# A change to a kernel

A Trainium2 kernel in raw Bass. Each change is traced through the code before it is run; then its result is given, and at the end why.

## The inputs

From the reference program:

~~~python
kernel_name = 'mk_conv_attn_hybrid_d2_conv_nchw256_r2_53d833'
~~~

The reference program's inputs, by name, type and shape:

~~~text
x: float32 [4, 128, 32, 32]
L0_conv_theta_w: float32 [64, 128]
L0_conv_phi_w: float32 [64, 128]
L0_conv_proj_w: float32 [128, 128]
L1_attn_Wk: float32 [128, 128]
L1_attn_bk: float32 [128]
L1_attn_Wq: float32 [128, 128]
L1_attn_bq: float32 [128]
L1_attn_Wv: float32 [128, 128]
L1_attn_bv: float32 [128]
L1_ffn_Wg: float32 [128, 8]
L1_ffn_bg: float32 [8]
L1_ffn_W1: float32 [8, 128, 512]
L1_ffn_b1: float32 [8, 512]
L1_ffn_W2: float32 [8, 512, 128]
L1_ffn_b2: float32 [8, 128]
~~~

## The kernel

This version passes the check below. Parts that the changes do not touch are left out, as marked.

~~~python
import math
from contextlib import ExitStack
import concourse.bass as bass
from concourse import mybir
F32 = mybir.dt.float32
F16 = mybir.dt.float16
BF16 = mybir.dt.bfloat16
I32 = mybir.dt.int32
U32 = mybir.dt.uint32
ALU = mybir.AluOpType
ACT = mybir.ActivationFunctionType
AX = mybir.AxisListType
P = 128
B = 4
S = 1024
T = S // P
TT = B * T
PAIRS = T // 2
UNITS = 2 * B
# ... lines 20 to 23 left out
HALF = 512
VW = P + 1
# ... lines 26 to 28 left out
E = 8
HID = 512
HC = HID // P
TR = 2 * P
CAP = TT * P + TR
# ... lines 34 to 40 left out
ROW = 2 * P + 4
PADS = E + E
IN_BUFS = 8
Y_BUFS = 24
def build(nc, x, theta_w, phi_w, proj_w, Wk, bk, Wq, bq, Wv, bv, Wg, bg, W1, b1, W2, b2, out):
    ds = bass.ds
    with ExitStack() as ctx:
# ... lines 48 to 51 left out
        def sem(name):
            return ctx.enter_context(nc.semaphore(name))
        X = sb("X", [P, B, S], F32)
        X16 = sb("X16", [P, 2, S], F16)
        X16h, X16l = (X16[:, j] for j in range(2))
        TOK = sb("TOK", [P, TT, P], F32)
        ZZ = sb("ZZ", [P, TT, ROW], F16)
        ZN = ZZ[:, :, 2 * P:ROW].bitcast(I32)
        QK = sb("QK", [P, 3, 4, S], F16)
        QH, QL, KH, KL = (QK[:, :, j, :] for j in range(4))
        VH = sb("VH", [P, 4, T, VW], F16)
        VL = sb("VL", [P, 4, T, P], F16)
        EH = sb("EH", [P, 2, T, S], F16)
        EL = sb("EL", [P, 2, T, S], F16)
        E32 = sb("E32", [P, 2, S], F32)
        mx = sb("mx", [P, T], F32)
# ... lines 68 to 79 left out
        svec = sb("svec", [P, 2], F32)
# ... lines 81 to 104 left out
        picked = sb("picked", [P, E, T], F16)
        tri = sb("tri", [P, P], F16)
# ... lines 107 to 118 left out
        padid = sb("padid", [P, PADS, 2, 2], I32)
        zer = sb("zer", [P, 2, 2 * P], F16)
        EH0, EH1 = (EH[:, j].rearrange("p a b -> p (a b)") for j in range(2))
        EL0, EL1 = (EL[:, j].rearrange("p a b -> p (a b)") for j in range(2))
# ... lines 123 to 139 left out
        tabi = sb("tabi", [P, 2, FIRST + SECOND + REST], I32)
        padrow = sb("padrow", [P, E], I32)
        ones16f = sb("ones16f", [P, 2 * E], F32)
        W1H = sb("W1H", [P, E * HID], F16)
# ... lines 144 to 150 stand in the diff
        zT = EH0[:, IN_BUFS * 2 * ROW:IN_BUFS * 2 * ROW + 4 * TR].rearrange("p (b h r) -> p b h r", b=2, h=2)
        hh, hl = (EH1[:, at:at + 2 * HC * TR].rearrange("p (b r) -> p b r", b=2)
                  for at in (4 * TR, 4 * TR + 2 * HC * TR))
        y32 = [t.bitcast(F32)[:, TR * b:TR * (b + 1)].rearrange("p (q c) -> p q c", q=2)
               for t in (EL0, QK0[:, 8 * S:]) for b in range(t.shape[1] // (2 * TR))]
        yid = sb("yid", [P, Y_BUFS, 2], U32)
        VL0 = VL[:].rearrange("p a t c -> p (a t c)")
        half = EL1.shape[1] // 2
        yin = [t.bitcast(F32).rearrange("p (t s c) -> p t s c", t=T, s=2)
               for t in (EL1[:, 0:half], EL1[:, half:], VL0, EH0[:, half:])]
        zbuf = nc.dram_tensor("zbuf", [E * CAP + E * TR, ROW], F16, kind="Internal").ap()
        ybuf = nc.dram_tensor("ybuf", [2 * TT * P + PADS * TR, P], F32, kind="Internal").ap()
        SC = ps("SC", [P, 2, HALF])
        MX = ps("MX", [P, S])
        PV = ps("PV", [P, 2, HALF])
# ... lines 166 to 171 stand in the diff
        const_ready = sem("const_ready")
        zero_ready = sem("zero_ready")
        preset = sem("preset")
        vecs = sem("vecs")
        augmented = sem("augmented")
        aug_full = sem("aug_full")
# ... lines 178 to 183 stand in the diff
        w_hi = sem("w_hi")
        w_ready = sem("w_ready")
        x_hi = sem("x_hi")
        x_lo = sem("x_lo")
        mx_full = sem("mx_full")
        mx_free = sem("mx_free")
# ... lines 190 to 211 left out
        iotas = sem("iotas")
        tri_zero = sem("tri_zero")
        wexp_in = sem("wexp_in")
        wexp_scaled = sem("wexp_scaled")
        wexp_lo = sem("wexp_lo")
# ... lines 217 to 231 left out
        pad_static = sem("pad_static")
# ... lines 233 to 254 left out
        def slot(u):
            return (0, 2, 1)[u % 3]
# ... lines 257 to 289 left out
        def rows_half(h):
            return MX[:, h * HALF:(h + 1) * HALF].bitcast(F16)
        def rank_sums(c):
            return PR[:, 1, T * E:3 * T * E] if c < 2 else MX[:, HALF:HALF + 2 * E * T]
# ... lines 294 to 300 left out
        def second_half(g, p):
            if isinstance(g, int) and g == PAIRS * UNITS - 1:
                return g * 4 + p + 3
            return g * 4 + (p + 5)
        def late_pair(u, a, i):
            if isinstance(i, int) and i == 0:
# ... lines 307 to 310 left out
        def load_experts(engine, registers, j):
            n = len(registers)
            engine.load(registers, tabi[0:1, 1, ds(j, n)])
# ... lines 314 to 317 left out
        def _(sp):
# ... lines 319 to 321 left out
            for b in range(B):
                sp.dma_start(X[:, b, :], x[b]).then_inc(x_in[b], 16)
            for j, (w, bias) in enumerate(((Wq, bq), (Wk, bk), (Wv, bv))):
                sp.dma_start(W32[:, 2 + j, :], w).then_inc(b_in, 16)
# ... lines 326 to 365 stand in the diff
                sp.dma_start(rows_[:, :, 0:2 * P], zer[:]).then_inc(pad_done, 16)
                sp.dma_start(rows_[:, :, 2 * P:ROW], padid[:, e].bitcast(F16)).then_inc(pad_done, 16)
            def load_tile(j):
# ... lines 369 to 371 left out
                r = sp.value_load(tabi[0:1, 0, j:j + 1], min_val=0, max_val=(E * CAP + E * TR) // TR - 1)
                sp.dma_start(tin[:, b], zbuf[ds(r * TR, TR), :].rearrange("(q p) r -> p q r", q=2)) \
                    .then_inc(tin_full[b], 16)
            H = T // 2
            def load_outputs(k, first, n):
                y_rows = ybuf[2 * P * first:2 * P * (first + n), :].rearrange("(t p s) c -> p t s c", p=P, s=2)
                t = first % T
                sp.dma_start(yin[first // T][:, t:t + n], y_rows).then_inc(y_in[k], 16)
            def store(k):
                sp.wait_ge(o_ready, k + 1)
                c = slice(k % 2 * HALF, (k % 2 + 1) * HALF)
                sp.dma_start(out[k // 2][:, c], X[:, k // 2, c]).then_inc(out_done, 16)
# ... lines 384 to 388 left out
            sp.wait_ge(pad_static, 16 * 2 * E)
# ... lines 390 to 415 left out
        def _(pool):
# ... lines 417 to 423 left out
            iot(ZN[:, :, 0], [[2 * P, TT]], base=0, channel_multiplier=2).then_inc(iotas, 1)
            nc.gpsimd.memset(padid[:, :, :, 1], 2 * E).then_inc(iotas, 1)
            iot(padid[:, :, :, 0], [[TR, PADS], [P, 2]], base=2 * TT * P - 1, channel_multiplier=1) \
                .then_inc(iotas, 1)
            nc.gpsimd.memset(zer[:], 0.0).then_inc(iotas, 1)
            kw = dict(channel_multiplier=0, allow_small_or_imprecise_dtypes=True)
            iot(iota_e[:], [[1, E], [0, T]], base=0, **kw).then_inc(iotas, 1)
            iot(tile_ends[:], [[TR, MT]], base=0, **kw).then_inc(iotas, 1)
            iot(iotaj[:], [[1, REST]], base=0, **kw).then_inc(iotas, 1)
            iot(ecap[:], [[CAP, E]], base=0, **kw).then_inc(iotas, 1)
            iot(ecapt[:], [[CT, E]], base=0, **kw).then_inc(iotas, 1)
            iot(start[:], [[CAP, E]], base=0, **kw).then_inc(iotas, 1)
            nc.gpsimd.memset(restart[:], 1.0).then_inc(iotas, 1)
            nc.gpsimd.memset(ones16f[:], 1.0).then_inc(iotas, 1)
            nc.gpsimd.memset(tri[:], 1.0).then_inc(tri_zero, 1)
            pool.wait_ge(tri_zero, 1)
            pool.wait_ge(iotas, 12)
            nc.gpsimd.affine_select(out=tri[:], in_=tri[:], compare_op=ALU.is_gt, fill=0.0, base=0,
                                    pattern=[[1, P]], channel_multiplier=-1).then_inc(iotas, 1)
            nc.gpsimd.memset(restart[:, :, 0:1], 0.0).then_inc(iotas, 1)
# ... lines 444 to 450 left out
            pool.wait_ge(pick_zero, 1)
            for r in (0, 32):
                k = slice(r, r + E)
# ... lines 454 to 459 stand in the diff
                    nc.gpsimd.indirect_dma_start(
                        out=zbuf, out_offset=bass.IndirectOffsetOnAxis(ap=posi[:, q, t:t + 1], axis=0),
                        in_=ZZ[:, t, :], in_offset=None).then_inc(scattered[t // T], 16)
            IN_UNIT = 4
            for s in STEPS:
                u, a, _, _ = roles(s)
                before = pair_before(s)
                if s >= UNITS or (u is None and a is None and before is None):
                    continue
                def normalise(a_, i):
                    n = i + (PAIRS * a_ + 1)
                    t = ds(i * 2 + T * (a_ % B), 2)
                    k = ds(i * 2, 2)
                    def wide(r, first=0):
                        return r.unsqueeze(2).to_broadcast([P, 2, P - first])
                    pool.wait_ge(mv_ready, 2 * i + (T * a_ + 2))
                    nc.gpsimd.tensor_tensor(ZC[:], TOK[:, t, :], wide(mv[:, a_ % 2, k, 0]), ALU.subtract) \
# ... lines 477 to 481 left out
                def split_last(i):
                    pool.wait_ge(z_ready, i + 1)
                    t = T * (a % B) + 2 * i
                    nc.gpsimd.tensor_tensor(ZZ[:, t:t + 2, P + 1:2 * P], (Z, ZC)[i % 2][:, :, 1:P], ZZ[:, t:t + 2, 1:P],
                                            ALU.subtract).then_inc(z_split, 1)
                def split(a_, i):
                    pool.wait_ge(zh_ready, i + (PAIRS * a_ + 1))
                    t = ds(i * 2 + T * (a_ % B), 2)
                    nc.gpsimd.tensor_tensor(ZZ[:, t, P + 1:2 * P], Z[:, :, 1:P], ZZ[:, t, 1:P], ALU.subtract) \
                        .then_inc(z_split, 1)
                def e_low(w, i):
                    pool.wait_ge(sc_free, second_half(i + PAIRS * w, 1) + 2)
                    c = slice(HALF, S)
                    nc.gpsimd.tensor_tensor(EL[:, w % 2, ds(i * 2, 2), c], E32h[1], EH[:, w % 2, ds(i * 2, 2), c],
                                            ALU.subtract).then_inc(e32_free[1], 1)
                def pair(i, before):
                    if before is not None:
                        normalise(*before)
                        split(*before)
                    late = late_pair(u, a, i)
# ... lines 502 to 530 stand in the diff
                                pool.wait_ge(rows_ready, 1)
                                scatter(0, 2)
                            pair(i, (a, i - 1))
                        scatter(2, 2)
# ... lines 535 to 542 stand in the diff
                        scatter(IN_UNIT * (i + 1), IN_UNIT)
                        split_last(i)
            for b in range(1, B):
                pool.wait_ge(rows_ready, b + 1)
# ... lines 547 to 557 left out
        def _(pe):
            def mm(o, w, r, start, stop):
                return nc.tensor.matmul(o, w, r, start=start, stop=stop)
# ... lines 561 to 564 left out
            for s in STEPS:
                u, a, m, v = roles(s)
                n_mx = mx_pairs(s)
                def residual_stream():
                    pe.wait_ge(x_in[v], 16)
                    pe.wait_ge(mx_free, n_mx)
                    for t in range(T):
                        last = nc.tensor.transpose(MX[:, t * P:(t + 1) * P], X[:, v, t * P:(t + 1) * P], ident32[:])
                    last.then_inc(mx_full, 1)
# ... lines 574 to 576 left out
                def transposes(i):
                    bank, _ = product(v, "rows")
                    o_ = rows_product()
                    pe.wait_ge(pr_free[bank], used(v, "rows", i) + 1)
                    pe.wait_ge(z_split, i + (PAIRS * (v - B) + 2))
                    for h in range(2):
                        for q in range(2):
                            t = i * 2 + (T * (v % B) + q)
                            at = h * 256 + q * P
                            last = mm(o_[:, at:at + P], ZZ[:, ds(t, 1), h * P:(h + 1) * P], ident16[:], True, True)
                    last.then_inc(pr_full[bank], 1)
                def stream():
                    return (KH[:, slot(v)], KL[:, slot(v)]) if lay else (X16h, X16l)
                def values(i):
# ... lines 591 to 595 left out
                    for q in range(2):
                        c = i * 256 + q * P
                        o_ = o[:, q * P:(q + 1) * P]
                        mm(o_, xh[:, ds(c, P)], W16[:, lay, 2, 0, :], True, False)
                        mm(o_, xh[:, ds(c, P)], W16[:, lay, 2, 1, :], False, False)
                        last = mm(o_, xl[:, ds(c, P)], W16[:, lay, 2, 0, :], False, True)
                    last.then_inc(pr_full[bank], 1)
                def projected(name, i):
                    bank, o_ = product(v, name)
                    j = 0 if name == "queries" else 1
                    pe.wait_ge(pr_free[bank], used(v, name, i) + 1)
                    xh, xl = stream()
                    mm(o_, W16[:, lay, j, 0, :], xh[:, ds(i * 256, 256)], True, False)
                    mm(o_, W16[:, lay, j, 0, :], xl[:, ds(i * 256, 256)], False, False)
# ... lines 610 to 618 stand in the diff
                    w = slot(x)
                    n = i + PAIRS * x
                    kh = KH[:, w, ds(i * 256 + p * P, P)]
                    kl = KL[:, w, ds(i * 256 + p * P, P)]
                    if h == 0:
                        pe.wait_ge(sc_free, p + 1 if x == 0 and isinstance(i, int) and i == 0 else first_half(n, p))
                    else:
                        pe.wait_ge(sc_free, second_half(n, p))
                    c = slice(h * HALF, (h + 1) * HALF)
                    o_ = SC[:, p, :]
                    mm(o_, kh, QH[:, w, c], True, False)
                    if x >= B:
                        mm(o_, kh, QL[:, w, c], False, False)
                        last = mm(o_, kl, QH[:, w, c], False, True)
                    else:
                        last = mm(o_, kl, QL[:, w, c], False, True)
                    last.then_inc(sc_full, 1)
                def outputs(i, p):
                    pe.wait_ge(pv_free, i * 2 + (T * a + p + 1))
                    o_ = PV[:, p, 0:VW]
                    for j in range(T):
                        e = ds(i * 256 + p * P, P)
                        mm(o_, EH[:, a % 2, j, e], VH[:, a % 4, j, :], j == 0, False)
                        mm(o_[:, 0:P], EH[:, a % 2, j, e], VL[:, a % 4, j, :], False, False)
                        last = mm(o_, EL[:, a % 2, j, e], VH[:, a % 4, j, :], False, j == T - 1)
                    last.then_inc(pv_full, 1)
                def router(o_, c):
                    mm(o_, X16h[:, c], WG16[:, 0, :], True, False)
                    mm(o_, X16l[:, c], WG16[:, 0, :], False, False)
                    return mm(o_, X16h[:, c], WG16[:, 1, :], False, True)
                def logits(i):
                    bank, o_ = product(v, "logits")
# ... lines 651 to 654 left out
                    for t in range(2 * i, 2 * i + 2):
                        last = router(o_[:, t * E:(t + 1) * E], slice(t * P, (t + 1) * P))
                    if i == PAIRS - 1:
                        last.then_inc(pr_full[bank], 1)
                def rank(c):
# ... lines 660 to 662 left out
                    else:
                        pe.wait_ge(mx_free, n_mx + 3)
                    flat = picked[:].rearrange("p e t -> p (e t)")
                    mm(rank_sums(c)[:, 0:E * T], tri[:], flat, True, True)
                    mm(rank_sums(c)[:, E * T:], ones16[:, 0:P], flat, True, True).then_inc(rank_full, 1)
                def rows_whole():
                    for h in range(2):
                        if h == 0:
                            pe.wait_ge(mx_free, n_mx + 1)
                        elif s > UNITS:
                            pe.wait_ge(rank_read, B - 1)
                        for t in range(h * PAIRS, (h + 1) * PAIRS):
                            if t % 2 == 0:
                                pe.wait_ge(z_split, t // 2 + (PAIRS * (v - B) + 2))
                            for k in range(2):
                                at = k * HALF + t % PAIRS * P
                                last = nc.tensor.transpose(rows_half(h)[:, at:at + P],
                                                           ZZ[:, T * (v % B) + t, k * P:(k + 1) * P], ident16[:])
                        last.then_inc(mx_full, 1)
                def logits_whole():
                    if s > UNITS:
                        full, o_ = last_logits, MX[:, 0:T * E]
                    else:
                        bank, o_ = product(v, "logits")
# ... lines 687 to 689 left out
                    for h in range(2):
                        pe.wait_ge(mx_free, n_mx + h + 2)
                        for t in range(h * PAIRS, (h + 1) * PAIRS):
                            last = router(o_[:, t * E:(t + 1) * E], slice(t * P, (t + 1) * P))
                    last.then_inc(full, 1)
                if a is None and v is None or s == UNITS + 1:
                    continue
                if s == -1:
                    pe.wait_ge(preset, 5)
# ... lines 699 to 704 stand in the diff
                        scores(u, i, 0, 0)
                    if first and v is not None and v < B:
                        residual_stream()
                    if v is not None and B <= v < UNITS:
# ... lines 709 to 713 left out
                    if first and m is not None:
# ... lines 715 to 718 left out
                    if first and a is not None:
# ... lines 720 to 737 left out
                    if first and v is not None and v < B:
# ... lines 739 to 774 left out
                if s == 0:
                    pe.wait_ge(aug_copied, 1)
                    mm(GR[:, 2 * P:3 * P], WT32[:, 0, :], WT32[:, 1, :], True, True).then_inc(gram_full, 1)
                with pe.Fori(2, PAIRS) as i:
                    pair(i, False, rest=True)
            FT = [PR[:, h, :].bitcast(F16) for h in range(2)]
            def rows_T(j, b, n):
# ... lines 782 to 784 left out
                for h in range(2):
                    for q in range(2):
                        at = h * TR + q * P
                        last = nc.tensor.transpose(FT[b % 2][:, at:at + P], tin[:, b, q, h * P:(h + 1) * P], ident16[:])
                last.then_inc(zt_full, 1)
            def hidden(j, b, first):
                pe.wait_ge(zt_ready, j + 1)
                if not first:
                    pe.wait_ge(hl_ready, j - 1)
                e = expert(pe, tile_expert, b)
                for c in range(HC):
                    o_ = WIDE[b % 2][:, c * TR:(c + 1) * TR]
                    w = ds(e * HID + c * P, P)
                    mm(o_, W1H[:, w], zT[:, b % 2, 0, :], True, False)
                    mm(o_, W1H[:, w], zT[:, b % 2, 1, :], False, False)
                    last = mm(o_, W1L[:, w], zT[:, b % 2, 0, :], False, True)
                last.then_inc(h_full, 1)
            def output(j, b, first, carried_over=False):
                pe.wait_ge(hl_ready, j + 1)
                if not first:
                    pe.wait_ge(y_ready, j - 1)
                e = expert(pe, last_experts if carried_over else tile_expert, b % 2 if carried_over else b)
                both = [W2HL[:, ds(e * HC + c, 1), :, :] for c in range(HC)]
                mine = pick[:, ds(e, 1), :]
                for q in range(2):
                    o_ = MX[:, (b % 2) * HALF + q * TR:(b % 2) * HALF + (q + 1) * TR]
                    for c in range(HC):
                        k = slice(c * TR + q * P, c * TR + (q + 1) * P)
                        if c < HC - 1:
                            mm(o_, hh[:, b % 2, k], both[c], c == 0, False)
                            mm(o_[:, 0:P], hl[:, b % 2, k], both[c][:, :, 0, :], False, False)
                        else:
                            mm(o_[:, 0:P], hl[:, b % 2, k], both[c][:, :, 0, :], False, False)
                            mm(o_[:, 0:P], mine, B2[:], False, False)
                            last = mm(o_, hh[:, b % 2, k], both[c], False, True)
                last.then_inc(y_full, 1)
            pe.wait_ge(table_ready, 2)
            tile_expert = expert_registers(pe, "pe_expert", IN_BUFS)
            last_experts = expert_registers(pe, "pe_last_expert", 2)
            load_experts(pe, tile_expert, 0)
            pe.wait_ge(pr_free[0], uses_before(UNITS + 2, 0) + 1)
# ... lines 826 to 831 stand in the diff
            pe.wait_ge(rank_read, 2)
            rows_T(None, 1, 16)
            rows_T(2, 2, 16)
# ... lines 835 to 839 left out
            for j in range(2, R):
                hidden(j, j, False)
                if j == 2:
                    pe.wait_ge(last_logits_read, 1)
                    pe.wait_ge(wexp_lo, 2 * PAIRS)
# ... lines 845 to 872 left out
            for b in range(B):
                if b == 0:
                    pe.wait_ge(y_ready, NT)
                for t in range(T):
# ... lines 877 to 879 left out
                    last = nc.tensor.transpose(WIDE[b % 2][:, t * P:(t + 1) * P], TOK[:, T * b + t, :], ident32[:])
                    if t % PAIRS == PAIRS - 1:
                        last.then_inc(o_full, 1)
        @block.scalar
        def _(act):
            def cp(o, i_, scale=1.0):
                return nc.scalar.activation(o, i_, ACT.Copy, scale=scale)
            nc.scalar.preload_act_table_set("natural_log_exp_and_others")
            act.wait_ge(wt_full, 1)
            for j in range(2):
                for h in range(2):
                    cp(W16[:, 0, j, 0, CE * h:CE * h + CE], SC[:, 0, CE * j:CE * j + CE], WS)
            cp(W16[:, 0, 2, 0, :], SC[:, 0, P:2 * P], WS).then_inc(w_hi, 1)
            def later_weights():
                act.wait_ge(aug_full, 1)
                cp(WT32[:].rearrange("p a b -> p (a b)"), GR[:, 0:2 * P]).then_inc(aug_copied, 1)
                cp(W16[:, 1, 2, 0, :], W32[:, 4, :], WS)
                cp(WG16[:, 0, :], Wg32[:], WS).then_inc(w_hi, 1)
                act.wait_ge(b2_in, 32)
                act.wait_ge(b2_zeroed, 1)
                for r in (0, 32):
                    cp(B2[r:r + E, :], B232[r:r + E, :], WS).then_inc(b2_high, 1)
            def gram_high():
                act.wait_ge(gram_full, 1)
                cp(W16[:, 1, 0, 0, :], GR[:, 2 * P:3 * P], WS).then_inc(w_hi, 1)
            FT = [PR[:, h, 0:TR].bitcast(F16) for h in range(2)]
            def rows_T(j):
                act.wait_ge(zt_full, j + 1)
                cp(zT[:, j % 2].rearrange("p h r -> p (h r)"), FT[j % 2]).then_inc(zt_ready, 1)
            for s in STEPS:
                u, a, m, v = roles(s)
                n_mx = mx_pairs(s)
                def high_x():
                    if v > 0:
                        for h in range(3):
                            act.wait_ge(pr_full[h], uses_before(v, h))
                    act.wait_ge(x_in[v], 16)
                    cp(X16h[:], X[:, v, :]).then_inc(x_hi, 1)
# ... lines 918 to 929 stand in the diff
                    o = X16 if v >= UNITS else QK[:, slot(v), 2:4, :]
                    cp(o[:, :, ds(i * 256, 256)], rows_product().rearrange("p (h c) -> p h c", h=2)) \
                        .then_inc(pr_free[bank], 1)
                def values(i):
                    bank, product_ = product(v, "values")
                    act.wait_ge(pr_full[bank], used(v, "values", i) + 1)
                    cp(VH[:, v % 4, ds(i * 2, 2), 0:P], product_, 1 / WS).then_inc(pr_high[bank], 1)
                def projected(name, i):
                    bank, product_ = product(v, name)
                    act.wait_ge(pr_full[bank], used(v, name, i) + 1)
                    c = ds(i * 256, 256)
                    if name == "queries":
                        cp(QH[:, slot(v), c], product_, 1 / WS).then_inc(pr_high[bank], 1)
                    else:
                        cp(KH[0:CE, slot(v), c], product_[0:CE, :], 1 / WS)
                        cp(KL[CE:P, slot(v), c], product_[CE:P, :], 1 / WS).then_inc(pr_high[bank], 1)
                def exponentials(x, i, p, h):
                    g = i + PAIRS * x
                    sc = SCALE[0 if x < B else 1]
                    c = slice(h * HALF, (h + 1) * HALF)
                    if h == 0:
                        act.wait_ge(sc_full, p + 1 if x == 0 and isinstance(i, int) and i == 0 else first_half(g, p))
# ... lines 952 to 956 left out
                    nc.scalar.activation(EH[:, x % 2, ds(i * 2 + p, 1), c], SC[:, p, :], ACT.Exp, scale=sc) \
                        .then_inc(sc_free, 1)
                def rstds(a_, i):
                    k = i + (PAIRS * a_ + 1)
                    act.wait_ge(mv_ready, 2 * i + (T * a_ + 2))
                    nc.scalar.activation(lnv[:], mv[:, a_ % 2, ds(i * 2, 2), 1], ACT.Ln, bias=lnc[:, 0:1]) \
# ... lines 963 to 965 left out
                routed = v is not None and v >= UNITS and not whole(v)
                def pair(i, before, first=False):
                    late = late_pair(u, a, i)
# ... lines 969 to 976 stand in the diff
                        transposed(3 * i)
                    if u is not None:
                        exponentials(u, i, 1, 0)
                    if before is not None:
                        rstds(*before)
                    if late is not None:
                        exponentials(*late, 0, 1)
                    if routed and i == 0:
                        transposed(1)
                    if v is not None and v < UNITS:
                        values(i)
                    if late is not None:
                        exponentials(*late, 1, 1)
                    if routed and i == 0:
                        transposed(2)
                    if v is not None and v < UNITS:
# ... lines 993 to 999 stand in the diff
                    n = PAIRS * (a_ - UNITS + 2) + i
                    act.wait_ge(shifted, n + 1)
                    act.wait_ge(z_split, PAIRS * a_ + i + (1 if n == 0 else 0))
                    for q in range(2):
                        k = 2 * i + q
                        t = T * (a_ % B) + k
                        for o_ in ((Z, ZC)[n % 2][:, q, 1:P], ZZ[:, t, 1:P]):
                            last = nc.scalar.activation(o_, TOK[:, t, 1:P], ACT.Identity,
                                                        scale=rstd[:, a_ % 2, k:k + 1], bias=nmr[:, a_ % 2, k:k + 1])
                    last.then_inc(z_ready, 1)
                def turned():
                    for h in range(2):
                        act.wait_ge(mx_full, n_mx + h + 1)
                        c = slice(h * HALF, (h + 1) * HALF)
                        cp(X16[:, :, c], rows_half(h).rearrange("p (k c) -> p k c", k=2)).then_inc(mx_free, 1)
                def second_weights(i):
                    act.wait_ge(wexp_in, 16)
                    g = slice(i * T, (i + 1) * T)
                    cp(W2HL[:, g, 0, :], Xg[:, g, :], WS).then_inc(wexp_scaled, 1)
                if s == UNITS - 2:
                    pair(0, before, True)
                    for i in range(1, PAIRS):
                        pair(i, (a, i - 1))
# ... lines 1023 to 1025 left out
                    continue
                if s == UNITS - 1:
                    pair(0, before, True)
                    for i in range(1, PAIRS):
                        pair(i, (a, i - 1))
# ... lines 1031 to 1033 left out
                    continue
# ... lines 1035 to 1063 left out
            def gelu(j):
                b = j % 2
                act.wait_ge(h_full, j + 1)
                nc.scalar.activation(WIDE[b], WIDE[b], ACT.Gelu, scale=1 / WS).then_inc(h_ready, 1)
# ... lines 1068 to 1070 left out
                cp(hh[:, b, :], WIDE[b]).then_inc(hh_ready, 1)
# ... lines 1072 to 1078 left out
            for k in range(2 * B):
                act.wait_ge(o_full, k + 1)
                c = slice(k % 2 * HALF, (k % 2 + 1) * HALF)
                cp(X[:, k // 2, c], WIDE[k // 2 % 2][:, c]).then_inc(o_ready, 1)
        @block.vector
        def _(dve):
            nc.vector.memset(nvec[:], -1.0)
            nc.vector.memset(svec[:, 0:1], 1.0)
            nc.vector.memset(svec[:, 1:2], WS).then_inc(vecs, 1)
            nc.vector.memset(ones16[:], 1.0).then_inc(const_ready, 1)
            nc.vector.memset(B2[:], 0.0).then_inc(b2_zeroed, 1)
            dve.wait_ge(vecs, 1)
            nc.vector.memset(nvec[0:1, :], 0.0)
            nc.vector.memset(svec[0:1, 0:1], 1.0 / CST)
            nc.vector.memset(svec[0:1, 1:2], WS / CST).then_inc(vecs, 1)
# ... lines 1094 to 1096 left out
            nc.vector.memset(rec[:], 0.0).then_inc(mx_free, 1)
            nc.vector.memset(lnc[:, 0:1], EPS)
            nc.vector.memset(lnc[:, 1:2], math.log(RK)).then_inc(sc_free, 2)
            nc.vector.memset(lnv[:], 0.0).then_inc(e32_free[0], 1)
            nc.vector.memset(Z[:], 0.0).then_inc(e32_free[1], 1)
            nc.vector.memset(nt[:], 0.0).then_inc(pr_free[0], 1)
            nc.vector.memset(r0[:], 0.0).then_inc(pr_free[1], 1)
# ... lines 1104 to 1109 stand in the diff
                    w = W16[:, 0, j, :, CE * h:CE * h + CE]
                    nc.vector.scalar_tensor_tensor(out=w[:, 1, :], in0=SC[:, 0, CE * j:CE * j + CE], scalar=WS,
# ... lines 1112 to 1117 stand in the diff
                nc.vector.scalar_tensor_tensor(out=W32[:, 2:5, :], in0=W0b[:], scalar=nvec[:, 0:1],
                                               in1=W32[:, 2:5, :], op0=ALU.mult, op1=ALU.add)
                dve.wait_ge(g_in, 48)
                nc.vector.scalar_tensor_tensor(out=Wg32[:], in0=Wg0b[:], scalar=nvec[:, 0:1], in1=Wg32[:],
                                               op0=ALU.mult, op1=ALU.add).then_inc(vecs, 1)
                dve.wait_ge(vecs, 3)
                nc.vector.tensor_scalar(Wg32[:], Wg32[:], svec[:, 0:1], None, ALU.mult)
                nc.vector.tensor_scalar(W32[:, 2:5, :], W32[:, 2:5, :], svec[:, 0:1], None, ALU.mult) \
                    .then_inc(augmented, 1)
            def later_weights():
                dve.wait_ge(w_hi, 3)
                for o, i_ in ((W16[:, 1, 0, :, :], GR[:, 2 * P:3 * P]), (W16[:, 1, 2, :, :], W32[:, 4, :])):
                    nc.vector.scalar_tensor_tensor(out=o[:, 1, :], in0=i_, scalar=WS, in1=o[:, 0, :], op0=ALU.mult,
                                                   op1=ALU.subtract).then_inc(w_ready, 1)
                nc.vector.scalar_tensor_tensor(out=WG16[:, 1, :], in0=Wg32[:], scalar=WS, in1=WG16[:, 0, :],
                                               op0=ALU.mult, op1=ALU.subtract).then_inc(w_ready, 1)
                dve.wait_ge(b2_high, 2)
                r = slice(32, 32 + E)
                nc.vector.scalar_tensor_tensor(out=B2[r, :], in0=B232[r, :], scalar=WS, in1=B2[r, :], op0=ALU.mult,
                                               op1=ALU.subtract).then_inc(b2_ready, 1)
            dve.wait_ge(const_ready, 2)
            dve.wait_ge(iotas, 14)
# ... lines 1140 to 1145 left out
            def tops(c):
# ... lines 1147 to 1152 left out
                nc.vector.tensor_tensor(gap[:, c, :], top[:, :, 1], top[:, :, 0], ALU.subtract).then_inc(gap_ready, 1)
                link(nc.vector.memset(spare[:], 0.0))
                link(nc.vector.tensor_copy(topf[:], topi[:, :, 0:2].rearrange("p t s -> p s t")))
            def picks(c):
                nc.vector.tensor_copy(ZN[:, T * c:T * c + T, 1], topf[:, 0, :])
                for q in range(2):
                    last = nc.vector.tensor_tensor(hot[:, q], iota_e[:],
# ... lines 1160 to 1167 left out
            def place(c):
# ... lines 1169 to 1177 left out
                last = nc.vector.tensor_tensor(start[:], rank_base[:, :, T - 1],
                                               sums_[:, E * T:].rearrange("p (e t) -> p e t", e=E)[:, :, T - 1], ALU.add)
                last.then_inc(rank_read, 1)
                dve.wait_ge(rank_read, c + 1)
                for q in range(2):
                    last = nc.vector.tensor_tensor(mine[:, q], hot[:, q], rows[:], ALU.mult)
                link(last)
                for q in range(2):
                    last = nc.vector.reduce_sum(posf[:, q, :], mine[:, q].rearrange("p e t -> p t e"), AX.X)
                link(last)
                nc.vector.tensor_copy(posi[:, :, T * c:T * c + T], posf[:]).then_inc(rows_ready, 1)
            def counted_tiles(o, op, less):
                link(nc.vector.scalar_tensor_tensor(out=cnt[:], in0=start[:], scalar=float(less), in1=ecap[:],
                                                    op0=ALU.subtract, op1=ALU.subtract))
                link(nc.vector.tensor_tensor(over[:], cnt[:].unsqueeze(2).to_broadcast([P, E, MT]),
                                             tile_ends[:].unsqueeze(1).to_broadcast([P, E, MT]), op))
                link(nc.vector.reduce_sum(o, over[:], AX.X))
            def table(at, n, segs):
                j0 = slice(at, at + n)
# ... lines 1197 to 1199 left out
                link(nc.vector.tensor_tensor(skip[:, 0:segs], bases[:, 1:segs + 1], bases[:, 0:segs], ALU.subtract))
                link(nc.vector.tensor_tensor(skip[:, 0:segs], skip[:, 0:segs], tiles[:, 0:segs], ALU.subtract))
# ... lines 1202 to 1205 left out
                nc.vector.reduce_sum(tabf[:, 1, j0], past, AX.X)
                link(nc.vector.reduce_sum(tabf[:, 0, j0], jump, AX.X))
# ... lines 1208 to 1214 left out
            def full_tiles(at, n):
                link(nc.vector.tensor_tensor(bases[:, 0:E], ecapt[:], done[:], ALU.add))
                link(nc.vector.tensor_tensor(tiles[:, 0:E], takes[:], done[:], ALU.subtract))
                table(at, n, E)
                link(nc.vector.tensor_scalar(upto[:], ends[:, 0:E], float(n), None, ALU.min))
                nc.vector.tensor_tensor(takes[:, 1:E], upto[:, 1:E], upto[:, 0:E - 1], ALU.subtract)
                link(nc.vector.tensor_copy(takes[:, 0:1], upto[:, 0:1]))
                link(nc.vector.tensor_tensor(done[:], done[:], takes[:], ALU.add))
            def last_counts():
                link(nc.vector.tensor_tensor(bases[:, 0:E], ecapt[:], done[:], ALU.add))
                link(nc.vector.tensor_tensor(bases[:, E:2 * E], ecapt[:], touched[:], ALU.add))
                link(nc.vector.tensor_tensor(tiles[:, 0:E], touched[:], done[:], ALU.subtract))
                counted_tiles(takes[:], ALU.is_gt, 0)
                link(nc.vector.tensor_tensor(tiles[:, E:2 * E], takes[:], touched[:], ALU.subtract))
            for s in STEPS:
                u, a, m, v = roles(s)
                n_mx = mx_pairs(s)
# ... lines 1232 to 1237 stand in the diff
                    return nc.vector.scalar_tensor_tensor(out=o, in0=i_, scalar=scale, in1=hi, op0=ALU.mult,
                                                          op1=ALU.subtract)
                def values(i):
                    bank, product_ = product(v, "values")
                    dve.wait_ge(pr_high[bank], highs(v, "values", i) + 1)
                    low(VL[:, v % 4, ds(i * 2, 2), :], product_.rearrange("p (t c) -> p t c", c=P),
                        VH[:, v % 4, ds(i * 2, 2), 0:P]).then_inc(pr_free[bank], 1)
                def queries(i):
                    bank, product_ = product(v, "queries")
                    dve.wait_ge(pr_high[bank], highs(v, "queries", i) + 1)
                    c = ds(i * 256, 256)
                    r_ = slice(CE if v < B else 0, P)
                    low(QL[r_, slot(v), c], product_[r_, :], QH[r_, slot(v), c]).then_inc(pr_free[bank], 1)
                def keys(i):
                    bank, product_ = product(v, "keys")
                    dve.wait_ge(pr_high[bank], highs(v, "keys", i) + 1)
                    c = ds(i * 256, 256)
                    r_ = slice(CE, P)
                    low(KH[r_, slot(v), c], product_[r_, :], KL[r_, slot(v), c]).then_inc(pr_free[bank], 1)
# ... lines 1257 to 1263 stand in the diff
                        dve.wait_ge(row_in[h], 16 * PAIRS * m)
                    nc.vector.tensor_scalar(mx16[:, h, :], mx[:, PAIRS * h:PAIRS * (h + 1)],
                                            -1.0 / (TOP if m < B else CST), None, ALU.mult).then_inc(mx_scaled, 1)
# ... lines 1267 to 1270 left out
                def e_low(i):
                    g = i + PAIRS * u
                    dve.wait_ge(sc_free, (2 if g == 0 else first_half(g, 1)) + 2)
                    c = slice(0, HALF)
                    nc.vector.tensor_tensor(EL[:, u % 2, ds(i * 2, 2), c], E32h[0], EH[:, u % 2, ds(i * 2, 2), c],
                                            ALU.subtract).then_inc(e32_free[0], 1)
                def e_low_late(w, i):
                    dve.wait_ge(sc_free, second_half(i + PAIRS * w, 1) + 2)
                    c = slice(HALF, S)
                    nc.vector.tensor_tensor(EL[:, w % 2, 2 * i:2 * i + 2, c], E32h[1],
                                            EH[:, w % 2, 2 * i:2 * i + 2, c], ALU.subtract).then_inc(e32_free[1], 1)
# ... lines 1282 to 1285 left out
                def residual(i, p):
                    k = i * 2 + (T * a + p)
                    t = ds(i * 2 + (T * (a % B) + p), 1)
# ... lines 1289 to 1291 left out
                def statistics(i, p):
                    nc.vector.bn_stats(stats[:, p, :], TOK[:, ds(i * 2 + (T * (a % B) + p), 1), :]) \
# ... lines 1294 to 1314 left out
                def split(a_, i):
# ... lines 1316 to 1318 left out
                    nc.vector.tensor_tensor(ZZ[:, t:t + 2, P + 1:2 * P], (Z, ZC)[n % 2][:, :, 1:P], ZZ[:, t:t + 2, 1:P],
                                            ALU.subtract).then_inc(z_split, 1)
# ... lines 1321 to 1330 left out
                def second_weights(i):
                    dve.wait_ge(wexp_scaled, PAIRS + (i + 2) % PAIRS + 1)
                    g = slice(i * T, (i + 1) * T)
                    nc.vector.scalar_tensor_tensor(out=W2HL[:, g, 1, :], in0=Xg[:, g, :], scalar=WS,
                                                   in1=W2HL[:, g, 0, :], op0=ALU.mult, op1=ALU.subtract) \
                        .then_inc(wexp_lo, 1)
# ... lines 1337 to 1339 left out
                def pair(i, before):
# ... lines 1341 to 1441 left out
            def low_halves(j):
# ... lines 1443 to 1446 left out
                nc.vector.tensor_tensor(hl[:, b, :], WIDE[b], hh[:, b, :], ALU.subtract).then_inc(hl_ready, 1)
            def output(j):
# ... lines 1449 to 1456 left out
                nc.vector.reduce_sum(y32[b], sums, AX.X).then_inc(y_ready, 1)
# ... lines 1458 to 1519 left out
~~~

## The check

Each version is built for the chip and then run in the instruction-level simulator with its race detector on. The run must end, and the outputs must be finite and agree with the reference within bounds. A version can fail by a data race, a semaphore race, a deadlock, NaN or inf, wrong values, a read of memory that it has not written, or a refusal by the build. The simulator fills memory that was never written with NaN and refuses most reads of bytes that still belong to an earlier tile.

## Change 1, to the kernel above

~~~diff
--- before.py
+++ after.py
@@ -144,7 +144,8 @@
         W1L = sb("W1L", [P, E * HID], F16)
         QK0 = QK[:].rearrange("p a b c -> p (a b c)")
         W2HL = QK0[:, 0:8 * S].rearrange("p (g k d) -> p g k d", g=E * HC, k=2)
-        W10b = [t[:].bitcast(F32) for t in (W1H, W1L)]
+        W10b = [EH1[:, h * PAIRS * S:(h + 1) * PAIRS * S].bitcast(F32) for h in range(2)]
+        W1w = EL1.bitcast(F32)
         Xw = X[:].rearrange("p a b -> p (a b)")
         Xg = Xw.rearrange("p (g d) -> p g d", g=E * HC)
         tin = EH0[:, 0:IN_BUFS * 2 * ROW].rearrange("p (b q r) -> p b q r", q=2, r=ROW)
@@ -166,6 +167,7 @@
         PR = ps("PR", [P, 2, HALF])
         GR = PV[:, 1, 0:3 * P]
         WIDE = [t[:].rearrange("p b n -> p (b n)") for t in (SC, PV)]
+        first_maxima = (WIDE[0], MX[:])
         x_in = [sem(f"x_in{b}") for b in range(B)]
         w_in = sem("w_in")
         b_in = sem("b_in")
@@ -178,6 +180,7 @@
         aug_copied = sem("aug_copied")
         gram_full = sem("gram_full")
         w1_in = sem("w1_in")
+        w1_row_in = sem("w1_row_in")
         w1_zeroed = sem("w1_zeroed")
         w1_augmented = sem("w1_augmented")
         wt_full = sem("wt_full")
@@ -326,40 +329,40 @@
                 sp.dma_start(W0b[:, j, :], w[0, :].partition_broadcast(P)).then_inc(b_in, 16)
             sp.dma_start(Wg32[:], Wg).then_inc(g_in, 16)
             sp.dma_start(Wg0b[:], Wg[0, :].partition_broadcast(P)).then_inc(g_in, 16)
+            sp.dma_start(W1w.rearrange("p (e h) -> p e h", e=E), W1.rearrange("e d h -> d e h")).then_inc(w1_in, 16)
+            for e in range(E):
+                sp.dma_start(W10b[e // PAIRS][1:P, e % PAIRS * HID:(e % PAIRS + 1) * HID],
+                             W1[e, 0, :].partition_broadcast(P - 1)).then_inc(w1_row_in, 16)
             sp.wait_ge(b_in, 16 * 6)
             for j, bias in enumerate((bq, bk, bv)):
                 sp.dma_start(W32[0:1, 2 + j, :], bias).then_inc(b_in, 16)
             sp.wait_ge(g_in, 16 * 2)
             sp.dma_start(Wg32[0:1, :], bg).then_inc(g_in, 16)
-            for e in range(E):
-                sp.dma_start(W10b[e // PAIRS][:, e % PAIRS * HID:(e % PAIRS + 1) * HID],
-                             W1[e, 0, :].partition_broadcast(P)).then_inc(w1_in, 16)
-            sp.wait_ge(iotas, 7)
-            unused = zbuf[E * CAP:, :].rearrange("(n q p) r -> n p q r", q=2, p=P)
-            for n in range(E):
-                sp.dma_start(unused[n, :, :, 0:2 * P], zer[:]).then_inc(pad_static, 16)
-                sp.dma_start(unused[n, :, :, 2 * P:ROW], padid[:, E + n].bitcast(F16)).then_inc(pad_static, 16)
             for r in (0, 32):
                 sp.dma_start(B232[r:r + E, :], b2).then_inc(b2_in, 16)
+            sp.wait_ge(w1_in, 16)
+            sp.dma_start(W1w[0:1], b1).then_inc(w1_in, 16)
+            def unused_tiles():
+                sp.wait_ge(iotas, 7)
+                unused = zbuf[E * CAP:, :].rearrange("(n q p) r -> n p q r", q=2, p=P)
+                for n in range(E):
+                    sp.dma_start(unused[n, :, :, 0:2 * P], zer[:]).then_inc(pad_static, 16)
+                    sp.dma_start(unused[n, :, :, 2 * P:ROW], padid[:, E + n].bitcast(F16)).then_inc(pad_static, 16)
             def row(m, h):
                 sp.wait_ge(mx_scaled, 2 * m + h + 1)
                 for t in range(PAIRS):
                     c = h * HALF + t * P
                     sp.dma_start(QL[0:1, slot(m), c:c + P], mx16[:, h, t:t + 1]).then_inc(row_in[h], 16)
             for m in range(UNITS):
-                if m == UNITS - 1:
-                    sp.wait_ge(wexp_lo, PAIRS)
-                    sp.dma_start(Xw.rearrange("p (e c d) -> p e c d", e=E, c=HC),
-                                 W2.rearrange("e (c h) d -> h e c d", c=HC)).then_inc(wexp_in, 16)
                 row(m, 0)
                 if m == 2:
                     sp.wait_ge(x_lo, B)
                     sp.wait_ge(mx_full, mx_base(1) + 1)
-                    sp.dma_start(Xw.rearrange("p (e h) -> p e h", e=E), W1.rearrange("e d h -> d e h")).then_inc(w1_in, 16)
+                    sp.dma_start(Xw.rearrange("p (e c d) -> p e c d", e=E, c=HC),
+                                 W2.rearrange("e (c h) d -> h e c d", c=HC)).then_inc(wexp_in, 16)
                 row(m, 1)
-                if m == 2:
-                    sp.wait_ge(w1_in, 16 * (1 + E))
-                    sp.dma_start(Xw[0:1], b1).then_inc(w1_in, 16)
+                if m == 0:
+                    unused_tiles()
             def pad(e):
                 r = sp.value_load(padrow[0:1, e:e + 1], min_val=e * CAP, max_val=e * CAP + TT * P)
                 rows_ = zbuf[ds(r, TR), :].rearrange("(q p) r -> p q r", q=2)
@@ -454,6 +457,17 @@
                 nc.gpsimd.tensor_copy(pick[k], ident32[k, k].unsqueeze(2).to_broadcast([E, E, P])) \
                     .then_inc(picks_made, 1)
                 pool.wait_ge(picks_made, r // 32 + 1)
+            pool.wait_ge(w1_zeroed, 2)
+            pool.wait_ge(w1_row_in, 16 * E)
+            pool.wait_ge(w1_in, 32)
+            for i in range(PAIRS):
+                c = slice(i * S, (i + 1) * S)
+                nc.gpsimd.tensor_tensor(W1w[:, c], W1w[:, c], W10b[i // 2][:, i % 2 * S:(i % 2 + 1) * S],
+                                        ALU.subtract).then_inc(w1_augmented, 1)
+            for i in range(PAIRS):
+                pool.wait_ge(wexp_scaled, i + 1)
+                c = slice(i * S, (i + 1) * S)
+                nc.gpsimd.tensor_tensor(W1L[:, c], W1w[:, c], W1H[:, c], ALU.subtract).then_inc(wexp_lo, 1)
             def scatter(first, n):
                 for k in range(first, first + n):
                     t, q = divmod(k, 2)
@@ -502,29 +516,7 @@
                     if late is not None:
                         e_low(*late)
                 if s < UNITS - 1:
-                    def low_weights(i):
-                        pool.wait_ge(wexp_scaled, i + 1)
-                        c = ds(i * S, S)
-                        nc.gpsimd.tensor_tensor(W1L[:, c], Xw[:, c], W1H[:, c], ALU.subtract).then_inc(wexp_lo, 1)
-                    if s == 3:
-                        pool.wait_ge(w1_in, 16 * (2 + E))
-                        for t in W10b:
-                            nc.gpsimd.memset(t[0:1, :], 0.0).then_inc(w1_zeroed, 1)
-                        pool.wait_ge(w1_zeroed, 2)
-                    def expert_rows(i):
-                        c = slice(i * S, (i + 1) * S)
-                        nc.gpsimd.tensor_tensor(Xw[:, c], Xw[:, c], W10b[i // 2][:, i % 2 * S:(i % 2 + 1) * S],
-                                                ALU.subtract).then_inc(w1_augmented, 1)
                     pair(0, before)
-                    if s == 3:
-                        expert_rows(0)
-                    if s == 5:
-                        low_weights(0)
-                    if s == 3:
-                        for i in range(1, PAIRS):
-                            pair(i, (a, i - 1))
-                            expert_rows(i)
-                        continue
                     if s == UNITS - 2:
                         for i in range(1, PAIRS):
                             if i == PAIRS - 1:
@@ -535,8 +527,6 @@
                         continue
                     with pool.Fori(1, PAIRS) as i:
                         pair(i, None if a is None else (a, i - 1))
-                        if s == 5:
-                            low_weights(i)
                 else:
                     pair(0, before)
                     for i in range(PAIRS - 1):
@@ -610,9 +600,13 @@
                     last = mm(o_, W16[:, lay, j, 1, :], xh[:, ds(i * 256, 256)], False, True)
                     last.then_inc(pr_full[bank], 1)
                 def maxima(i, p):
-                    pe.wait_ge(mx_free, i * 2 + (n_mx + p + 1))
+                    if s == -1:
+                        pe.wait_ge(mx_free, i * 2 + (n_mx + p) if p else i * 2 + n_mx)
+                    else:
+                        pe.wait_ge(mx_free, i * 2 + (n_mx + p + 1))
+                    o_ = first_maxima[p] if s == -1 else MX
                     for h in range(2):
-                        last = mm(MX[:, h * HALF:(h + 1) * HALF], QH[:, slot(m), ds(i * 256 + p * P, P)],
+                        last = mm(o_[:, h * HALF:(h + 1) * HALF], QH[:, slot(m), ds(i * 256 + p * P, P)],
                                   KH[:, slot(m), h * HALF:(h + 1) * HALF], True, True)
                     last.then_inc(mx_full, 1)
                 def scores(x, i, p, h):
@@ -699,6 +693,8 @@
                 routed = v is not None and v >= UNITS and not whole(v)
                 def pair(i, first, second=False, rest=False):
                     late = late_pair(u, a, i)
+                    if first and u == 0:
+                        pe.wait_ge(mx_free, n_mx)
                     if first and u is not None:
                         pe.wait_ge(row_in[0], 16 * PAIRS * (u + 1))
                     if u is not None:
@@ -826,6 +822,7 @@
             rows_T(None, 0, 16)
             rows_whole()
             pe.wait_ge(sc_free, 2 + 4 * PAIRS * UNITS)
+            pe.wait_ge(wexp_lo, PAIRS)
             hidden(0, 0, True)
             logits_whole()
             pe.wait_ge(pr_free[1], uses_before(UNITS + B - 1, 1) + 1)
@@ -918,12 +915,13 @@
                 def residual_stream():
                     act.wait_ge(mx_full, n_mx)
                     cp(TOK[:, T * v:T * v + T, :], MX[:]).then_inc(mx_free, 1)
-                if s == 4:
-                    act.wait_ge(w1_augmented, PAIRS)
                 def first_weights(i):
+                    if isinstance(i, int):
+                        act.wait_ge(vecs, 2)
+                    act.wait_ge(w1_augmented, i + 1)
                     c = ds(i * S, S)
-                    cp(W1H[:, c], Xw[:, c], svec[:, 1:2])
-                    cp(Xw[:, c], Xw[:, c], svec[:, 1:2]).then_inc(wexp_scaled, 1)
+                    cp(W1H[:, c], W1w[:, c], svec[:, 1:2])
+                    cp(W1w[:, c], W1w[:, c], svec[:, 1:2]).then_inc(wexp_scaled, 1)
                 def transposed(i):
                     bank, product_ = product(v, "rows")
                     act.wait_ge(pr_full[bank], used(v, "rows", i) + 1)
@@ -969,8 +967,12 @@
                     if u is not None:
                         exponentials(u, i, 0, 0)
                     if first and v is not None and v < B:
-                        residual_stream()
-                        high_x()
+                        if s < 0:
+                            high_x()
+                            residual_stream()
+                        else:
+                            residual_stream()
+                            high_x()
                     if v is not None and B <= v < UNITS:
                         transposed(i)
                     if routed and i < 2:
@@ -993,7 +995,7 @@
                         projected("queries", i)
                     if v is not None and v < B:
                         projected("keys", i)
-                    if s == 4:
+                    if s == -1:
                         first_weights(i)
                 before = pair_before(s)
                 def normalise(a_, i):
@@ -1104,6 +1106,7 @@
             nc.vector.memset(mv[:], 0.0).then_inc(pr_free[2], 1)
             nc.vector.memset(nt2[:], 0.0).then_inc(pv_free, 2)
             nc.vector.memset(rstd[:], 0.0).then_inc(z_split, 1)
+            nc.vector.memset(W10b[0][0:1], 0.0).then_inc(w1_zeroed, 1)
             dve.wait_ge(w_hi, 1)
             for j in range(2):
                 for h in range(2):
@@ -1112,6 +1115,7 @@
                                                    in1=w[:, 0, :], op0=ALU.mult, op1=ALU.subtract)
             nc.vector.scalar_tensor_tensor(out=W16[:, 0, 2, 1, :], in0=SC[:, 0, P:2 * P], scalar=WS,
                                            in1=W16[:, 0, 2, 0, :], op0=ALU.mult, op1=ALU.subtract).then_inc(w_ready, 1)
+            nc.vector.memset(W10b[1][0:1], 0.0).then_inc(w1_zeroed, 1)
             def augment():
                 dve.wait_ge(vecs, 2)
                 dve.wait_ge(b_in, 16 * 9)
@@ -1232,6 +1236,8 @@
                 if v is not None and v < B:
                     dve.wait_ge(x_hi, v + 1)
                     nc.vector.tensor_tensor(X16l[:], X[:, v, :], X16h[:], ALU.subtract).then_inc(x_lo, 1)
+                if s == 1:
+                    dve.wait_ge(wexp_lo, PAIRS)
                 if a is not None and a < B:
                     dve.wait_ge(mx_free, mx_pairs(a - 2) + 1)
                 def low(o, i_, hi, scale=1 / WS):
@@ -1257,7 +1263,7 @@
                 def maxima(i, p):
                     dve.wait_ge(mx_full, i * 2 + (n_mx + p + 1))
                     t = i * 2 + p
-                    nc.vector.reduce_max(mx[:, t:t + 1], MX[:], AX.X).then_inc(mx_free, 1)
+                    nc.vector.reduce_max(mx[:, t:t + 1], first_maxima[p] if s == -1 else MX[:], AX.X).then_inc(mx_free, 1)
                 def scaled(h):
                     dve.wait_ge(mx_free, n_mx + PAIRS * (h + 1) + 1)
                     if m > 0:
~~~

### Trace

1. The diff, in order:
- `W10b` moves to `EH1` (2 × 4096 fp16 = 2 × 2048 fp32), and `W1w` is `EL1` as 4096 fp32.
- `first_maxima` = (`WIDE[0]` = SC, MX); new semaphore `w1_row_in`.
- SP: W1 and its row 0 load early, `unused_tiles` runs after `row(0, 1)`, W2 loads into `Xw` at m == 2.
- Pool: subtractions and low weights move before the step loop; the old ones go.
- PE: `maxima` at s == -1 gets new waits and targets; new waits on `mx_free` for u == 0 and on `wexp_lo` before `hidden(0)`.
- ACT: `first_weights` moves to s == -1; `high_x` goes before `residual_stream` for s < 0.
- DVE: two memsets of row 0, a wait on `wexp_lo` at s == 1, `reduce_max` reads `first_maxima[p]`.

2. Are all bytes of `W10b` and `W1w` written before Pool reads them? The row DMAs cover partitions 1..127, four experts × 512 = 2048 columns per half. The two memsets cover partition 0. Pool waits `w1_zeroed` 2, `w1_row_in` 128 and `w1_in` 32. The b1 DMA is issued after `sp.wait_ge(w1_in, 16)`, so 32 covers W1, then b1. The row DMAs and the memsets touch different partitions. Closed. Both are SBUF, legal for Pool.

3. Handshake of the weights. Pool: `w1_augmented` 1..4. ACT, s = -1, trip i: waits `i + 1`, writes `W1H`, scales `W1w`, increments `wexp_scaled`. Pool waits `i + 1`, then writes `W1L`. For i = 0 ACT waits 1 and Pool waits 1; for i = 3 both wait 4. Pool issues all four subtractions before its first wait on `wexp_scaled`, so no cycle forms. `svec` is complete at `vecs` 2, which ACT awaits on its integer trip, before later trips. DVE's second `w1_zeroed` comes after `w_hi` 1, which ACT gives before its steps. No cycle.

4. Reuse of `EH1`/`EL1`. ACT first writes `EH[:, 1]` for u = 1, after its own waits reached `w1_augmented` 4, when all reads of `W10b` are over. DVE's `e_low` writes `EL[:, 1]` at s = 1 behind `dve.wait_ge(wexp_lo, PAIRS)`. Pool's own later `e_low` first waits on `sc_free`, which ACT gives behind DVE's `e32_free`, so behind DVE's wait on `wexp_lo`. That chain is orderly.

5. `wexp_lo` has two incrementing engines. Pool gives 4; DVE's `second_weights` gives the rest and follows DVE's wait for 4. The new `pe.wait_ge(wexp_lo, PAIRS)` can therefore be met only by Pool's four. Closed, and it covers both `W1H` and `W1L`.

6. `Xw` at m == 2: W2 now arrives behind the same `x_lo` B and `mx_full` `mx_base(1) + 1` that guarded W1's load there, which cover the reads of X by DVE and the transposes. The removed `wexp_lo` wait guarded W1 in `Xw`, which no longer lives there. `unused_tiles` touches only `zbuf` past E*CAP; `pad_static` is still awaited later.

7. SC as a maxima target. Startup reads of SC end with `w_ready`. At s = 0 the new `pe.wait_ge(mx_free, n_mx)` stands before the first score, and n_mx then counts every earlier residual copy and maximum. Both banks of SC are free by then.

8. Semaphore `mx_free` at s = -1. DVE's line `mx_pairs(a - 2) + 1` shows v = s + 2, so s = -1 has v = 1 < B and m = 0: a residual stream and maxima together. Call N = n_mx.
- PE's residual transposes wait `mx_free` N and raise `mx_full` to N.
- ACT copies MX to TOK on `mx_full` N and adds 1 to `mx_free`.
- DVE's maximum (0,0) waits `mx_full` N+1 and also adds 1 to `mx_free`.
The old first maximum waited N+1, thus ACT's copy, before anything else could increment.

9. Now by hand. `maxima(0, 0)`: p = 0, wait N, already true; PE writes SC and gives `mx_full` N+1 with no regard to ACT. `maxima(0, 1)`: p = 1, wait `i * 2 + (n_mx + p)` = N+1, then PE writes MX. Two increments can make N+1: ACT's residual copy, or DVE's maximum (0,0), which read SC only. If DVE's comes first, PE overwrites MX while ACT is reading it for TOK.

10. Does anything put ACT's copy before DVE's maximum? ACT now runs `high_x()` before `residual_stream()` at s < 0. DVE's step opens with `dve.wait_ge(x_hi, v + 1)`; in the old order that wait implied that the copy had been issued earlier on ACT's queue, and the swap removes this. `mx_full` comes from PE alone. DVE's `values(0)` waits `pr_high`, which ACT gives after the copy, and would order the two if it precedes `maxima(0, 0)` on DVE. The body of DVE's `pair` is left out, so that link is not shown. The printed waits of the maxima themselves carry none.

11. Later trips. `maxima(1, 0)`: wait N+2. Maximum (0,0) precedes (0,1) on DVE, so every set of two increments contains (0,0), and SC is safe. `maxima(1, 1)`: N+3 needs three of copy, (0,0), (0,1), (1,0); DVE order makes (0,1) one of them. Middle and last trips (i = 3: N+6, N+7) behave likewise. `scaled(0)` waits N+5, needing all of the copy and four maxima. Only the first trip's N+1 is ambiguous.

12. The riskiest point is the wait for N+1 before the first maximum in MX at s = -1: it can be met by an ACT increment or by a DVE increment that nothing printed orders. The consequence is a write of MX under ACT's read, but the ambiguous wait comes before that write. All other moves close. The forecast is a semaphore race, with the data race on MX second, and a pass only if the unseen DVE order places `values` first.

Verdict before the run: it fails with a semaphore race (chance of passing: 23 in 100).

### Result

The version failed with a semaphore race.

~~~text
SemaphoreRace: PE (I-2357) waits for semaphore $124 mx_free >= 3, which can be met by Activation (I-10081) (incremented it to 3) and also by DVE (I-11681) (incremented it to 4): on hardware the wait may pass after either.
~~~

## Trying a fix

Step 9 found this fault. With `n_mx` = 2, `maxima(0, 1)` is PE's wait for `mx_free` >= 3; Activation's residual copy made 3 and DVE's maximum (0, 0) made 4. That first wait must count both, hence `n_mx + 2`; later trips inherit the order.

~~~diff
--- before.py
+++ after.py
@@ -602,5 +602,8 @@
                 def maxima(i, p):
                     if s == -1:
-                        pe.wait_ge(mx_free, i * 2 + (n_mx + p) if p else i * 2 + n_mx)
+                        if p == 1 and isinstance(i, int) and i == 0:
+                            pe.wait_ge(mx_free, n_mx + 2)
+                        else:
+                            pe.wait_ge(mx_free, i * 2 + (n_mx + p))
                     else:
                         pe.wait_ge(mx_free, i * 2 + (n_mx + p + 1))
~~~

Only the copy and maximum (0, 0) can reach 4 before `maxima(0, 1)` runs, so PE writes MX after the copy. Every later maximum follows that wait and DVE's order. Neither `high_x` nor the copy needs the second maximum, so no cycle appears. SC still takes maximum (0, 0) without the copy. The remaining risk is a second fault in the moved weights, or in left-out lines around the `EH1` and `EL1` reuse. Chance of passing: 80 in 100.

The patched version passed the check.

The pass bears out the cause and shows no second fault in the moved weights under this check; the patched version was not run on a chip. The patch cures the fault: with 4 required, PE's first maximum in MX needs both the copy and maximum (0, 0). It gives up one overlap, since that write no longer proceeds during DVE's read of SC. A separate semaphore for the copy would also do.

## Why change 1 failed

A wait for a count may leave an increment uncounted if that increment is ordered after the wait, or after the increments that it counted. Here each of the two could come first, so neither condition held. That the wait may pass after either comes from the race detector's message; the need for the order comes from the code. Before the change, PE's first maximum itself waited for the copy, so DVE had nothing to read, and no increment to give, until MX was free.

On a chip (not run) PE could overwrite MX during ACT's read. The Trainium skill's page on PSUM says that such an overlap raises a collision error and gives wrong data.

The trace in hindsight. Step 9 decided it, and its two suppliers are the ones named. Step 11 is false in "Only the first trip's N+1 is ambiguous": by its own sets, N+2 = 4 can be met by the copy and (0,0) or by (0,0) and (0,1). Its claims about SC and (0,1) hold. Step 10 left open whether `values` precedes the first maximum on DVE, in left-out lines; the result settles that nothing ordered the pair. Steps 4 and 7 also rest partly on left-out waits. The second fault named, PE's write of MX under ACT's read, is absent from the patched version, because the raised wait puts the copy first; the later trips' waits then come after that copy too.

To carry over. When a change lets a producer start one step earlier on a counting semaphore fed by two engines, list for each wait every set of increments that can reach its value, and check that each increment the wait leaves out is ordered after the wait or after the increments that it counts.
